# A change to a kernel

A Trainium2 kernel in Tile for eight cores. Each change is traced through the code before it is run; then its result is given, and at the end why.

## The inputs

From the reference program:

~~~python
kernel_name = 'mk_seq_preln_d2_jaxref_r8_fc35a2'
~~~

The reference program's inputs, by name, type and shape, before any split over the cores:

~~~text
L0_attn_x: bfloat16 [16, 256, 256]
L0_attn_wq: bfloat16 [256, 256]
L0_attn_wk: bfloat16 [256, 256]
L0_attn_wv: bfloat16 [256, 256]
L0_attn_wo: bfloat16 [256, 256]
L0_ffn_w_gate_up: bfloat16 [2048, 256]
L0_ffn_w_down: bfloat16 [256, 1024]
L1_attn_Wq: bfloat16 [256, 256]
L1_attn_bq: bfloat16 [256]
L1_attn_Wk: bfloat16 [256, 64]
L1_attn_bk: bfloat16 [64]
L1_attn_Wv: bfloat16 [256, 64]
L1_attn_bv: bfloat16 [64]
L1_attn_Wo: bfloat16 [64, 256]
L1_attn_bo: bfloat16 [256]
L1_ffn_Wg: bfloat16 [8, 256]
L1_ffn_W1: bfloat16 [8, 176, 256]
L1_ffn_W2: bfloat16 [8, 176, 256]
L1_ffn_W3: bfloat16 [8, 256, 176]
~~~

## The kernel

This version passes the check below.

~~~python
from contextlib import nullcontext
import numpy as np
import ml_dtypes
from concourse import bass, mybir
F32 = mybir.dt.float32
BF16 = mybir.dt.bfloat16
ALU = mybir.AluOpType
ACTF = mybir.ActivationFunctionType
AX = mybir.AxisListType
LAG = 1
LO, HI = 1e-30, 1e30
WARM = 13
FILL = (12, 8, 0)
KEEP = 0
SPLIT = 5
HEAD = 3
TANH = set()
KDT = F32
def input_shard_spec():
    return {"L0_attn_x": (("core_a", "core_b", "hbm"), None, None)}
def _consts():
    ident = np.eye(128)
    r = np.arange(128)
    dup = ((r[:, None] // 32 == r[None, :] // 32) & (r[:, None] % 16 == r[None, :] % 16)).astype(np.float64)
    inv = 1.0 / 10000.0 ** (np.arange(8) * 2.0 / 16)
    ang = np.arange(256)[None, :] * inv[r % 8][:, None]
    rr = (r % 32)[:, None]
    cs = np.where(rr < 16, np.cos(ang), np.where(rr < 24, -np.sin(ang), np.sin(ang)))
    mneg = np.where(r[None, :] <= r[:, None], 0.0, -30000.0)
    c1 = np.concatenate([ident, dup, cs, mneg], axis=1)
    sel8 = np.zeros((8, 128))
    for i in range(128):
        sel8[i // 16, i] = 0.5
    ones = np.ones((8, 256))
    c2 = np.concatenate([sel8, ones], axis=1)
    return c1.astype(ml_dtypes.bfloat16), c2.astype(ml_dtypes.bfloat16)
def kernel(tc, ins, outs):
    nc = tc.nc
    out = outs[0]
    c1_np, c2_np = _consts()
    c1_d = nc.inline_tensor(c1_np, name="kc1")
    c2_d = nc.inline_tensor(c2_np, name="kc2")
    V, S, G, T = nc.vector, nc.scalar, nc.gpsimd, nc.tensor
    with tc.sbuf_pool(name="w", bufs=1) as wp, tc.sbuf_pool(name="a", bufs=5) as ap, \
            tc.sbuf_pool(name="h", bufs=2) as hp, \
            tc.psum_pool(name="pa", bufs=2) as pa_, tc.psum_pool(name="pc", bufs=1) as pc:
        kept = {}
        def keep_(shape, dt, name):
            if name not in kept:
                kept[name] = wp.tile(shape, dt, name=name)
            return kept[name]
        def wt_(s, shape, dt=F32):
            return pc.tile(shape, dt, name=f"w{s}")
        def st_(s, shape, dt=F32):
            return pa_.tile(shape, dt, name=f"s{s}")
        def acc_(s, shape):
            return pc.tile(shape, F32, name=f"acc{s}")
        xin = [keep_([128, 2, 256], BF16, name=f"xin{s}") for s in range(2)]
        def load(name, shape, src, eng):
            t = keep_(shape, BF16, name=name)
            eng.dma_start(out=t[:], in_=src)
            return t
        def load_w(key, cols, eng):
            return load("w_" + key, [128, 2, cols], ins[key].rearrange("(k p) c -> p k c", p=128), eng)
        xsrc = lambda s: ins["L0_attn_x"][s].rearrange("(t p) d -> p t d", p=128)
        nc.sync.dma_start(out=xin[0][:], in_=xsrc(0))
        wq = load_w("L0_attn_wq", 256, nc.scalar)
        nc.sync.dma_start(out=xin[1][:], in_=xsrc(1))
        wk = load_w("L0_attn_wk", 256, nc.scalar)
        wv = load_w("L0_attn_wv", 256, nc.sync)
        c1 = load("c1", [128, 640], c1_d[:, :], nc.scalar)
        wo = load_w("L0_attn_wo", 256, nc.sync)
        ident = c1[:, 0:128]
        dup = c1[:, 128:256]
        cs = c1[:, 256:512]
        mneg = c1[:, 512:640]
        wz = keep_([128, 512], BF16, name="wz")
        V.memset(wz[:], 0.0)
        wd = keep_([128, 1], F32, name="wd")
        S.activation(out=wd[:], in_=wz[:, 0:1], func=ACTF.Exp)
        pz = acc_(1, [128, 512])
        for _ in range(WARM):
            T.matmul(pz[:], wz[:, 0:128], wz[:], start=True, stop=True)
        nhalf = keep_([128, 2], F32, name="nhalf")
        G.memset(nhalf[:], -0.5)
        vaug = []
        for s in range(2):
            a = keep_([128, 2, 16, 17], BF16, name=f"va0_{s}")
            G.memset(a[:, :, :, 16:17], 1.0)
            b = keep_([128, 2, 4, 17], BF16, name=f"va1_{s}")
            G.memset(b[:, :, :, 16:17], 1.0)
            vaug.append((a, b))
        ones = keep_([128, 128], BF16, name="ones")
        G.memset(ones[:], 1.0)
        nms = []
        for s in range(2):
            nms.append([])
            for i in range(2):
                t = keep_([128, 2, 128], BF16, name=f"nm{s}{i}")
                G.memset(t[:], 0.0)
                nms[s].append(t)
        def pad_l0(w, name):
            t = keep_([128, 2, 4, 128], BF16, name=name)
            tv = t[:].rearrange("p k g (j r) -> p (k g j) r", r=32)
            nv = w[:].rearrange("p k (h i) -> p (k h) i", i=16)
            V.tensor_copy(out=tv[:, :, 0:16], in_=nv)
            V.tensor_copy(out=tv[:, :, 16:24], in_=nv[:, :, 8:16])
            V.tensor_copy(out=tv[:, :, 24:32], in_=nv[:, :, 0:8])
            return t
        W = {}
        def prep0():
            W["q0"] = pad_l0(wq, "wqp")
            W["k0"] = pad_l0(wk, "wkp")
        def prep_ffn():
            W["guT"] = keep_([128, 2, 2048], BF16, name="wguT")
            nc.sync.dma_start_transpose(out=W["guT"][:], in_=ins["L0_ffn_w_gate_up"][:, :])
            W["dT"] = keep_([128, 8, 256], BF16, name="wdT")
            nc.sync.dma_start_transpose(out=W["dT"][:], in_=ins["L0_ffn_w_down"][:, :])
        def prep_l1_loads():
            W["l1q"] = load_w("L1_attn_Wq", 256, nc.sync)
            W["l1k"] = load_w("L1_attn_Wk", 64, nc.sync)
            W["l1v"] = load_w("L1_attn_Wv", 64, nc.sync)
            W["l1o"] = load("l1o", [64, 256], ins["L1_attn_Wo"][:, :], nc.sync)
            bias = keep_([1, 640], BF16, name="bias")
            for key, lo, n in (("bq", 0, 256), ("bk", 256, 64), ("bo", 384, 256)):
                nc.sync.dma_start(out=bias[0:1, lo:lo + n], in_=ins["L1_attn_" + key][None, :])
            W["bias"] = bias
            W["bvc"] = load("bvc", [64, 1], ins["L1_attn_bv"][:, None], nc.sync)
            W["wg8"] = load("wg8", [8, 256], ins["L1_ffn_Wg"][:, :], nc.sync)
        def prep_w3_loads():
            w3n = keep_([128, 2, 8, 176], BF16, name="w3n")
            for k in range(2):
                nc.sync.dma_start(out=w3n[:, k], in_=ins["L1_ffn_W3"][:, k * 128:(k + 1) * 128, :].rearrange("e d h -> d e h"))
            W["w3n"] = w3n
        def prep_moe_loads():
            for i in (1, 2):
                W[f"w{i}T"] = keep_([128, 2, 1408], BF16, name=f"w{i}T")
                nc.sync.dma_start_transpose(out=W[f"w{i}T"][:], in_=ins[f"L1_ffn_W{i}"].rearrange("e h d -> (e h) d"))
        def prep_w3():
            w3p = keep_([128, 2, 11, 8, 16], BF16, name="w3p")
            W["w3T"] = keep_([128, 11, 256], BF16, name="w3T")
            for k in range(2):
                for e in range(0, 8, 2):
                    cp = G.tensor_copy if (k, e) < (1, 4) else V.tensor_copy
                    if (k, e) == (1, 4):
                        while ("rope", 0, 2) not in W:
                            yield 0.3
                    with tc.issue_after(W["rope", 0, 2].ins) if (k, e) >= (1, 4) else nullcontext():
                      cp(out=w3p[:, k, :, e:e + 2].rearrange("p c e q -> p e c q"),
                         in_=W["w3n"][:, k, e:e + 2].rearrange("p e (q c) -> p e c q", q=16))
                nc.sync.dma_start_transpose(out=W["w3T"][:, :, k * 128:(k + 1) * 128], in_=w3p[:, k].rearrange("p c e q -> p (c e q)"))
        def prep_moe():
            yield 0
            W["wgT"] = keep_([128, 2, 8], BF16, name="wgT")
            pg = wt_(1, [128, 2, 256], BF16)
            for k in range(2):
                T.transpose(pg[:, k, 0:8], W["wg8"][:, k * 128:(k + 1) * 128], ident[0:8, 0:8])
            V.tensor_copy(out=W["wgT"][:], in_=pg[:, :, 0:8])
            pw = wt_(1, [128, 8])
            for k in range(2):
                T.matmul(pw[:], ones[:], W["wgT"][:, k, :], start=(k == 0), stop=(k == 1))
            W["wsum"] = keep_([128, 8], F32, name="wsum")
            V.tensor_copy(out=W["wsum"][:], in_=pw[:])
        def make_idf():
            W["idf"] = keep_([128, 128], F32, name="idf")
            with tc.issue_after(W["pow"].ins):
                G.tensor_copy(out=W["idf"][:], in_=ident)
        def pad_l1(src, dst, f=1.0):
            sv = src.rearrange("p h (i a) -> p h a i", a=2)
            d0 = dst[:, :, 0:16].rearrange("p h (a i) -> p h a i", a=2)
            for o, i in ((d0, sv), (dst[:, :, 16:24], sv[:, :, 1, :]), (dst[:, :, 24:32], sv[:, :, 0, :])):
                if f == 1.0:
                    G.tensor_copy(out=o, in_=i)
                else:
                    G.tensor_scalar_mul(o, i, f)
        def gsum(src, n, P, name):
            v = src.rearrange("p h (g d) -> p h g d", g=4)
            a = keep_([P, n, 16], F32, name=name + "a")
            b = keep_([P, n, 16], F32, name=name + "b")
            G.tensor_add(out=a[:], in0=v[:, :, 0, :], in1=v[:, :, 1, :])
            G.tensor_add(out=b[:], in0=v[:, :, 2, :], in1=v[:, :, 3, :])
            G.tensor_add(out=a[:], in0=a[:], in1=b[:])
            return a
        def prep_l1():
            l1qs = gsum(W["l1q"][:].rearrange("p k (h c) -> p (k h) c", c=64), 8, 128, "l1qs")
            W["q1"] = keep_([128, 2, 128], BF16, name="l1qp")
            pad_l1(l1qs[:], W["q1"][:].rearrange("p k (h r) -> p (k h) r", r=32), 0.25)
            yield 1
            W["k1"] = keep_([128, 2, 128], BF16, name="l1kp")
            pad_l1(W["l1k"][:].rearrange("p k (h c) -> p (k h) c", c=16), W["k1"][:].rearrange("p k (h r) -> p (k h) r", r=32))
            yield 1
            bias = W["bias"]
            bqs = gsum(bias[0:1, 0:256].rearrange("p (h c) -> p h c", c=64), 4, 1, "bqs")
            W["bq"] = keep_([1, 128], BF16, name="bqp")
            pad_l1(bqs[:], W["bq"][:].rearrange("p (h r) -> p h r", r=32), 0.25)
            yield 1
            W["bk"] = keep_([1, 128], BF16, name="bkp")
            pad_l1(bias[0:1, 256:320].rearrange("p (h c) -> p h c", c=16), W["bk"][:].rearrange("p (h r) -> p h r", r=32))
            bvr = keep_([64, 128], BF16, name="bvr")
            G.tensor_copy(out=bvr[:], in_=W["bvc"][:].to_broadcast([64, 128]))
            yield 1
            one = W["c2"][0:1, 128:384]
            pb = wt_(1, [128, 2])
            T.matmul(pb[:, 0:1], W["bq"][0:1, :], one[:, 0:1], start=True, stop=True)
            T.matmul(pb[:, 1:2], W["bk"][0:1, :], one[:, 0:1], start=True, stop=True)
            W["bcol"] = keep_([128, 2], F32, name="bcol")
            V.tensor_copy(out=W["bcol"][:], in_=pb[:])
            pcv = wt_(1, [128, 256])
            T.matmul(pcv[:], bvr[:], W["l1o"][:], start=True, stop=False)
            T.matmul(pcv[:], one[:, 0:128], bias[0:1, 384:640], start=False, stop=True)
            W["cvec"] = keep_([128, 256], F32, name="cvec")
            V.tensor_copy(out=W["cvec"][:], in_=pcv[:])
        wo_mm = {}
        def fill(s, n, after):
            if n:
                pz = acc_(s, [128, 512])
                with tc.issue_after(after.ins):
                    for _ in range(n):
                        T.matmul(pz[:, 0:256], wz[:, 0:128], wz[:, 0:256], start=True, stop=True)
        def resid_stats(res, parts, x, stats, keep=None):
            lst = [ap.tile([128, 6], F32, name=f"lnst{t}") for t in range(2)]
            lve = [ap.tile([128, 1], F32, name=f"lnve{t}") for t in range(2)]
            lmv = keep[0:2] if keep else [ap.tile([128, 2], F32, name=f"lnmv{t}") for t in range(2)]
            lrs = keep[2:4] if keep else [ap.tile([128, 1], F32, name=f"lnrs{t}") for t in range(2)]
            for t in range(2):
                if parts is not None:
                    V.tensor_add(out=res[:, t, :], in0=parts[t], in1=x[:, t, :])
                V.bn_stats(out=lst[t][:], in_=res[:, t, :])
            for t in range(2):
                V.bn_aggr(out=lmv[t][:], in_=lst[t][:])
                V.tensor_scalar_add(lve[t][:], lmv[t][:, 1:2], 1e-5)
                W["pow"] = G.tensor_tensor(out=lrs[t][:], in0=lve[t][:], in1=nhalf[:, 0:1], op=ALU.pow)
            stats[:] = list(zip(lmv, lrs))
        def transp(s, src, name):
            ps = wt_(s, [128, 2, 256], BF16)
            for t in range(2):
                for k in range(2):
                    T.transpose(ps[:, k, t * 128:(t + 1) * 128], src[:, t, k * 128:(k + 1) * 128], ident)
            dst = ap.tile([128, 2, 256], BF16, name=name, bufs=2)
            acts[s] = S.copy(out=dst[:], in_=ps[:])
            return dst
        def layernorm_T(s, x, st, xnT=None):
            xn = ap.tile([128, 2, 256], BF16, name="xn")
            ps = wt_(s, [128, 2, 256], BF16)
            xnT = ap.tile([128, 2, 256], BF16, name="xnT") if xnT is None else xnT
            for t in range(2):
                mv, rs = st[t]
                V.tensor_scalar(xn[:, t, :], x[:, t, :], mv[:, 0:1], rs[:, 0:1], ALU.subtract, ALU.mult)
                for k in range(2):
                    T.transpose(ps[:, k, t * 128:(t + 1) * 128], xn[:, t, k * 128:(k + 1) * 128], ident)
                S.copy(out=xnT[:, :, t * 128:(t + 1) * 128], in_=ps[:, :, t * 128:(t + 1) * 128])
            return xnT
        BLK = ((0, 0, 0), (128, 128, 0), (256, 128, 128))
        acts, count = {}, {}
        def preload(func, key=None):
            if key is not None:
                count[key] = count.get(key, 0) + 1
                if count[key] % 2:
                    return
            d = ap.tile([128, 1], F32, name="wd2")
            with tc.issue_after(acts[0].ins), tc.issue_after(acts[1].ins):
                S.activation(out=d[:], in_=wz[:, 0:1], func=func)
        def heads1(s, st, va, at):
            qk, kd, _ = st
            po = acc_(s, [128, 2, 4, 17])
            ps, pt = {}, {}
            def score(h):
                r0 = h * 32
                p = ps[h] = st_(s, [128, 384])
                for _ in range(KEEP):
                    T.matmul(p[:], wz[:, 0:128], wz[:, 0:384], start=True, stop=True)
                for lo, n, q0 in ((0, 128, 0), (128, 256, 128)):
                    T.matmul(p[:, lo:lo + n], qk[r0:r0 + 32, 0, q0:q0 + 128], kd[r0:r0 + 32, 0:n],
                             start=(lo == 0), stop=False, skip_group_check=True)
                for lo in (0, 256):
                    T.matmul(p[:, lo:lo + 128], ident, mneg, start=False, stop=True, skip_group_check=True)
            def soft(h):
                p = ps[h]
                nm = [ap.tile([128, 1], F32, name=f"nm{s}{t}") for t in range(2)]
                e = pt[h] = ap.tile([128, 384], BF16, name=f"pt{s}")
                for t, lo, n in ((0, 0, 128), (1, 128, 256)):
                    V.tensor_reduce(out=nm[t][:], in_=p[:, lo:lo + n], axis=AX.X, op=ALU.max, negate=True)
                for t, lo, n in ((0, 0, 128), (1, 128, 256)):
                    acts[s] = S.activation(out=e[:, lo:lo + n], in_=p[:, lo:lo + n], func=ACTF.Exp, bias=nm[t][:])
            def value(h):
                pp = wt_(s, [128, 384], BF16)
                for lo in (0, 128, 256):
                    T.transpose(pp[:, lo:lo + 128], pt[h][:, lo:lo + 128], ident)
                e = ap.tile([128, 384], BF16, name=f"ptT{s}")
                if h in (1, 3):
                    V.tensor_copy(out=e[:], in_=pp[:])
                else:
                    S.copy(out=e[:], in_=pp[:])
                T.matmul(po[:, 0, h, :], e[:, 0:128], va[:, 0, h, :], start=True, stop=True)
                T.matmul(po[:, 1, h, :], e[:, 128:256], va[:, 0, h, :], start=True, stop=False)
                T.matmul(po[:, 1, h, :], e[:, 256:384], va[:, 1, h, :], start=False, stop=True)
            score(0)
            yield 0.5
            score(1)
            for h in range(4):
                soft(h)
                yield 0.5
                if h + 2 < 4:
                    score(h + 2)
                value(h)
                yield 0.5
            rec = ap.tile([128, 2, 4], F32, name="rec1")
            V.reciprocal(rec[:], po[:, :, :, 16])
            V.tensor_mul(out=at[:, :, 0:64].rearrange("p t (h c) -> p t h c", c=16), in0=po[:, :, :, 0:16],
                         in1=rec[:, :, :, None].to_broadcast([128, 2, 4, 16]))
        def attention(x, s, l1, res, ln, use_max=True):
            nh = 4 if l1 else 16
            ng = nh // 4
            va = vaug[s][1 if l1 else 0]
            xnT = layernorm_T(s, x, ln)
            yield 4
            st = {}
            def front_a(g):
                pqk = wt_(s, [128, 2, 256])
                for i, w in enumerate((W["q1"], W["k1"]) if l1 else (W["q0"], W["k0"])):
                    for k in range(2):
                        lw = w[:, k, :] if l1 else w[:, k, g, :]
                        T.matmul(pqk[:, i, :], lw, xnT[:, k, :], start=(k == 0), stop=(k == 1))
                qk = ap.tile([128, 2, 256], BF16, name=f"qk{s}")
                if l1:
                    for i in (1, 0):
                        V.scalar_tensor_tensor(qk[:, i, :], pqk[:, i, :], W["bcol"][:, i:i + 1], cs, ALU.add, ALU.mult)
                else:
                    W["rope", s, g] = V.tensor_mul(out=qk[:], in0=pqk[:], in1=cs[:, None, :].to_broadcast([128, 2, 256]))
                st[g] = [qk, None, None]
            def front_b(g):
                pkd = wt_(s, [128, 256], KDT)
                T.matmul(pkd[:], dup, st[g][0][:, 1, :], start=True, stop=True)
                kd = ap.tile([128, 256], BF16, name=f"kd{s}")
                V.tensor_copy(out=kd[:], in_=pkd[:])
                st[g][1] = kd
            def rowmax(g):
                qk, kd, _ = st[g]
                nm = nms[s][g % 2]
                for j in range(4):
                    r0 = j * 32
                    pm = st_(s, [128, 384])
                    for lo, q0, k0 in BLK:
                        T.matmul(pm[:, lo:lo + 128], qk[r0:r0 + 32, 0, q0:q0 + 128], kd[r0:r0 + 32, k0:k0 + 128],
                                 start=(lo == 0), stop=(lo == 128), skip_group_check=True)
                    for lo in (0, 256):
                        T.matmul(pm[:, lo:lo + 128], ident, mneg, start=False, stop=True, skip_group_check=True)
                    V.tensor_reduce(out=nm[:, 0, r0:r0 + 1], in_=pm[:, 0:128], axis=AX.X, op=ALU.max, negate=True)
                    V.tensor_reduce(out=nm[:, 1, r0:r0 + 1], in_=pm[:, 128:384], axis=AX.X, op=ALU.max, negate=True)
                    yield 0.6
                pnm = wt_(s, [128, 256], BF16)
                for t in range(2):
                    T.transpose(pnm[:, t * 128:(t + 1) * 128], nm[:, t, :], ident)
                nmT = ap.tile([128, 256], BF16, name=f"nmT{s}")
                V.tensor_copy(out=nmT[:], in_=pnm[:])
                st[g][2] = nmT
            at = ap.tile([128, 2, 256], BF16, name="at", bufs=2)
            def scores(g, j):
                qk, kd, nmT = st[g]
                ps = []
                for jj in (j, j + 1):
                    ps.append(st_(s, [128, 384]))
                for lo, n, kc in ((0, 256, 0), (256, 128, 1)):
                    q0 = 256 - n
                    for i in range(2):
                        r0 = (j + i) * 32
                        T.matmul(ps[i][:, lo:lo + n], kd[r0:r0 + 32, kc * 128:(kc + 1) * 128], qk[r0:r0 + 32, 0, q0:256],
                                 start=(lo == 0), stop=not use_max, skip_group_check=True)
                    if use_max:
                        for i in range(2):
                            r0 = (j + i) * 32
                            T.matmul(ps[i][:, lo:lo + n], ones[r0:r0 + 32, :], nmT[r0:r0 + 32, q0:256], start=False, stop=True, skip_group_check=True)
                pts = []
                for i in range(2):
                    pt = ap.tile([128, 384], BF16, name=f"pt{s}")
                    acts[s] = S.activation(out=pt[:], in_=ps[i][:], func=ACTF.Exp, scale=0.25)
                    dv = pt[:].rearrange("p (c q) -> p c q", q=128)[:, 0:3:2, :]
                    G.affine_select(out=dv, in_=dv, pattern=[[0, 2], [1, 128]], compare_op=ALU.is_ge, fill=0.0, base=0, channel_multiplier=-1)
                    pts.append(pt)
                st[g, j] = pts
            def values(g, j):
                for i in range(2):
                    h = g * 4 + j + i
                    pt = st[g, j][i]
                    if h % 8 == 0:
                        st["po"] = acc_(s, [128, 2, 8, 17])
                    po = st["po"]
                    T.matmul(po[:, 0, h % 8, :], pt[:, 0:128], va[:, 0, h, :], start=True, stop=True)
                    T.matmul(po[:, 1, h % 8, :], pt[:, 128:256], va[:, 0, h, :], start=True, stop=False)
                    T.matmul(po[:, 1, h % 8, :], pt[:, 256:384], va[:, 1, h, :], start=False, stop=True)
                if h % 8 == 7 or h == nh - 1:
                    norm(h // 8)
            def norm(hb):
                n = min(8, nh)
                po = st["po"]
                rec = recs[s][:, hb] if not l1 else ap.tile([128, 2, 8], F32, name="rec")
                V.reciprocal(rec[:, :, 0:n], po[:, :, 0:n, 16])
                V.tensor_mul(out=at[:, :, hb * 128:hb * 128 + n * 16].rearrange("p t (h c) -> p t h c", c=16), in0=po[:, :, 0:n, 0:16],
                             in1=rec[:, :, 0:n, None].to_broadcast([128, 2, n, 16]))
            front_a(0)
            yield 1
            front_b(0)
            pv = wt_(s, [128, 2, 256])
            for t in range(2):
                o = pv[:, t, 0:nh * 16]
                for k in range(2):
                    T.matmul(o, xnT[:, k, t * 128:(t + 1) * 128], (W["l1v"] if l1 else wv)[:, k, :], start=(k == 0), stop=(k == 1))
            S.copy(out=va[:, :, :, 0:16], in_=pv[:, :, 0:nh * 16].rearrange("p t (h c) -> p t h c", c=16))
            yield 1
            if l1:
                yield from heads1(s, st[0], va, at)
            prev = None
            for g in range(0 if l1 else ng):
                if use_max:
                    yield from rowmax(g)
                for j in (0, 2):
                    scores(g, j)
                    yield 0.5
                    if g + 1 < ng:
                        (front_a if j == 0 else front_b)(g + 1)
                        yield 0.5
                    if prev is not None:
                        values(*prev)
                        yield 0.5
                    prev = (g, j)
            if not l1:
                values(*prev)
            pw = None
            if not l1:
                aT = transp(s, at, "aT")
                pw = wt_(s, [128, 2, 256])
                for t in range(2):
                    for k in range(2):
                        mm = T.matmul(pw[:, t, :], aT[:, k, t * 128:(t + 1) * 128], wo[:, k, :], start=(k == 0), stop=(k == 1))
            else:
                xb = ap.tile([128, 2, 256], F32, name="xb", bufs=2)
                with tc.issue_after(W["pow"].ins):
                    for t in range(2):
                        G.tensor_add(out=xb[:, t, :], in0=x[:, t, :], in1=W["cvec"][:])
                pa = wt_(s, [64, 256], BF16)
                for t in range(2):
                    T.transpose(pa[:, t * 128:(t + 1) * 128], at[:, t, 0:64], ident)
                aT = ap.tile([64, 256], BF16, name="aT1")
                acts[s] = S.copy(out=aT[:], in_=pa[:])
                pw = wt_(s, [128, 2, 256])
                for t in range(2):
                    mm = T.matmul(pw[:, t, :], aT[:, t * 128:(t + 1) * 128], W["l1o"][:], start=True, stop=True)
                x = xb
            resid_stats(res, [pw[:, t, :] for t in range(2)], x, ln)
            wo_mm[s] = mm
            preload(ACTF.Silu, "a1" if l1 else "a0")
            yield 3
        def up(s, c, lg, lu, xnT, name):
            pb = (wt_ if c % 3 == 2 and (name == "hh" or c >= 8) else st_)(s, [128, 2, 256])
            for i, lw in enumerate((lg, lu)):
                for k in range(2):
                    T.matmul(pb[:, i, :], lw(k), xnT[:, k, :], start=(k == 0), stop=(k == 1))
            a = ap.tile([128, 256], F32, name="sg")
            h = (hp.tile([128, 256], BF16, name=f"hm{c}") if name == "hm" else hh[s][c] if c < HEAD else ap.tile([128, 256], BF16, name=name))
            if (s, name) in TANH:
                th = ap.tile([128, 256], F32, name="th")
                S.activation(out=th[:], in_=pb[:, 0, :], func=ACTF.Tanh, scale=0.5)
                V.scalar_tensor_tensor(a[:], th[:], 1.0, pb[:, 0, :], ALU.add, ALU.mult)
                V.scalar_tensor_tensor(h[:], a[:], 0.5, pb[:, 1, :], ALU.mult, ALU.mult)
            else:
                acts[s] = S.activation(out=a[:], in_=pb[:, 0, :], func=ACTF.Silu)
                W[name, s] = V.tensor_mul(out=h[:], in0=pb[:, 1, :], in1=a[:])
            return h
        def down(acc, h, w, first, last):
            for t in range(2):
                r = T.matmul(acc[:, t * 256:(t + 1) * 256], h[:, t * 128:(t + 1) * 128], w, start=(first and t == 0), stop=last, skip_group_check=True)
            return r
        def ffn_chunk(s, c):
            return up(s, c, lambda k: W["guT"][:, k, c * 128:(c + 1) * 128], lambda k: W["guT"][:, k, 1024 + c * 128:1024 + (c + 1) * 128], xnf[s], "hh")
        def ffn_head(x, s, ln, use_max):
            layernorm_T(s, x, ln, xnf[s])
            if s == 1 and not use_max:
                fill(s, FILL[0], wo_mm[s])
            yield 4
            for c in range(HEAD):
                hs[s].append(ffn_chunk(s, c))
                yield 1
        def ffn_tail(x, s, res, ln, prep):
            acc = acc_(s, [128, 512])
            for c in range(HEAD, 8):
                hs[s].append(ffn_chunk(s, c))
                yield 1
                if c - HEAD < 4:
                    with tc.issue_after(W["hh", s].ins), (tc.issue_after(W["pow"].ins) if W["pow"] else nullcontext()):
                        next(prep, None)
                for n in range(max(0, c - 3) if c > HEAD else 0, c - 2):
                    down(acc, hs[s][n], W["dT"][:, n, :], n == 0, False)
            for c in range(5, 8):
                mm = down(acc, hs[s][c], W["dT"][:, c, :], False, c == 7)
            resid_stats(res, [acc[:, t * 256:(t + 1) * 256] for t in range(2)], x, ln)
            if s == 1:
                fill(s, FILL[2], mm)
            with tc.issue_after(W["hh", s].ins), tc.issue_after(W["pow"].ins), tc.issue_after(mm.ins):
                for _ in prep:
                    pass
            yield 3
        def moe(x, s, res, st):
            xh = ap.tile([128, 2, 256], BF16, name="xh", bufs=2)
            xl = ap.tile([128, 2, 256], BF16, name="xl", bufs=2)
            pxT = st_(s, [128, 2, 256])
            for t in range(2):
                c = slice(t * 128, (t + 1) * 128)
                for k in range(2):
                    T.transpose(pxT[:, k, c], x[:, t, k * 128:(k + 1) * 128], W["idf"][:])
                S.copy(out=xh[:, :, c], in_=pxT[:, :, c])
                V.tensor_sub(out=xl[:, :, c], in0=pxT[:, :, c], in1=xh[:, :, c])
            xnT = layernorm_T(s, x, st)
            if s == 1:
                fill(s, FILL[1], wo_mm[s])
            yield 4
            gate = {}
            def gating():
                pgs = wt_(s, [128, 2, 8])
                for t in range(2):
                    for n, (src, k) in enumerate(((xh, 0), (xh, 1), (xl, 0), (xl, 1))):
                        T.matmul(pgs[:, t, :], src[:, k, t * 128:(t + 1) * 128], W["wgT"][:, k, :], start=(n == 0), stop=(n == 3))
                sc = ap.tile([128, 2, 8], F32, name="sc")
                m8 = ap.tile([128, 2, 8], F32, name="m8")
                e8 = ap.tile([128, 2, 8], F32, name="e8")
                ge = ap.tile([128, 2, 8], F32, name="ge")
                for t in range(2):
                    mv, rs = st[t]
                    V.scalar_tensor_tensor(sc[:, t, :], W["wsum"][:], mv[:, 0:1], pgs[:, t, :], ALU.mult, ALU.subtract)
                    V.tensor_scalar(sc[:, t, :], sc[:, t, :], rs[:, 0:1], -1.0, ALU.mult, ALU.mult)
                for t in range(2):
                    V.max(out=m8[:, t, :], in_=sc[:, t, :])
                mh = ap.tile([128, 2, 1], F32, name="mh")
                V.tensor_add(out=mh[:], in0=m8[:, :, 0:1], in1=m8[:, :, 1:2])
                V.tensor_tensor(out=ge[:], in0=sc[:], in1=m8[:, :, 1:2].to_broadcast([128, 2, 8]), op=ALU.is_ge)
                for t in range(2):
                    V.scalar_tensor_tensor(e8[:, t, :], mh[:, t, :].to_broadcast([128, 8]), -0.5, sc[:, t, :], ALU.mult, ALU.add)
                S.activation(out=e8[:], in_=e8[:], func=ACTF.Tanh)
                yield 1
                wt = ap.tile([128, 2, 8], BF16, name="wt")
                V.scalar_tensor_tensor(wt[:], e8[:], 1.0, ge[:], ALU.add, ALU.mult)
                pwt = wt_(s, [8, 256], BF16)
                for t in range(2):
                    T.transpose(pwt[:, t * 128:(t + 1) * 128], wt[:, t, :], ident)
                wT = ap.tile([8, 256], BF16, name="wT")
                V.tensor_copy(out=wT[:], in_=pwt[:])
                pwb = wt_(s, [128, 256])
                T.matmul(pwb[:], W["c2"][:, 0:128], wT[:], start=True, stop=True)
                wb = ap.tile([128, 256], BF16, name="wb")
                S.copy(out=wb[:], in_=pwb[:])
                gate["wb"] = wb
            hs = []
            w1v = [W[n][:].rearrange("p k (m c) -> p k c m", c=11) for n in ("w1T", "w2T")]
            acc = acc_(s, [128, 512])
            gt_ = gating()
            done = 0
            for c in range(11):
                hs.append(up(s, c, lambda k: w1v[0][:, k, c], lambda k: w1v[1][:, k, c], xnT, "hm"))
                yield 1
                for _ in range(2):
                    if next(gt_, None) is not None:
                        yield 0.5
                if "wb" in gate:
                    while (done <= c - 2 or c == 10) and done < (11 if s == 0 else SPLIT):
                        h2 = ap.tile([128, 256], BF16, name="h2")
                        (V if done in (0, 1, 9, 10) else G).tensor_mul(out=h2[:], in0=hs[done][:], in1=gate["wb"][:])
                        down(acc, h2, W["w3T"][:, done, :], done == 0, done == 10)
                        done += 1
                        yield 0.3
            h2s = {}
            for t in range(2):
                for n in range(done, 11):
                    if t == 0:
                        h2s[n] = hp.tile([128, 256], BF16, name=f"h2_{n}", bufs=1)
                        (V if n >= 8 else G).tensor_mul(out=h2s[n][:], in0=hs[n][:], in1=gate["wb"][:])
                    T.matmul(acc[:, t * 256:(t + 1) * 256], h2s[n][:, t * 128:(t + 1) * 128], W["w3T"][:, n, :], start=False, stop=(n == 10), skip_group_check=True)
                V.tensor_add(out=res[:, t, :], in0=acc[:, t * 256:(t + 1) * 256], in1=x[:, t, :])
                if s == 1:
                    send(1 + t, every[1][t], res[:, t, :])
            if s == 0:
                send(0, every[0], res[:].rearrange("p t d -> p (t d)"))
            yield 2
        recs = [keep_([128, 2, 2, 8], F32, name=f"recs{s}") for s in range(2)]
        xnf = [keep_([128, 2, 256], BF16, name=f"xnf{s}") for s in range(2)]
        hh = [[keep_([128, 256], BF16, name=f"hh{s}{c}") for c in range(HEAD)] for s in range(2)]
        hs = [[], []]
        def layer0(s, use_max):
            ln = []
            hs[s].clear()
            resid_stats(xs[s][0], None, None, ln)
            if s == 0 and not use_max:
                prep0()
            yield from attention(xs[s][0], s, False, xs[s][1], ln, use_max)
            if s == 1 and not use_max:
                W["safe"] = count_safe()
            yield from ffn_head(xs[s][1], s, ln, use_max)
        def tail0(s):
            yield from ffn_tail(xs[s][1], s, xs[s][2], lns[s], (prep_l1, prep_moe)[s]())
        def layer1(s):
            yield from attention(xs[s][2], s, True, xs[s][3], lns[s])
            for cost in moe(xs[s][3], s, mine[s], lns[s]):
                yield cost * (0.1 if s == 0 else 1.0)
        lns = [[], []]
        def count_safe():
            ok = []
            for s in range(2):
                r = recs[s][:].rearrange("p b t h -> p (b t h)")
                ge = ap.tile([128, 32], F32, name="okge")
                V.tensor_scalar(ge[:], r, LO, None, ALU.is_ge)
                o = ap.tile([128, 32], BF16, name="ok")
                V.scalar_tensor_tensor(o[:], r, HI, ge[:], ALU.is_le, ALU.mult)
                ok.append(o)
            pk = st_(1, [1, 64])
            for s in range(2):
                T.matmul(pk[:, s * 32:s * 32 + 32], ones[:, 0:1], ok[s][:], start=True, stop=True)
            tot = keep_([1, 1], F32, name="oktot")
            V.tensor_reduce(out=tot[:], in_=pk[:], axis=AX.X, op=ALU.add)
            n = keep_([1, 1], mybir.dt.int32, name="okn")
            V.tensor_copy(out=n[:], in_=tot[:])
            return n
        def prep_chain():
            W["c2"] = load("c2", [8, 384], c2_d[:, :], nc.sync)
            prep_w3_loads()
            yield 0
            make_idf()
            with tc.issue_after(W["pow"].ins):
                yield from prep_w3()
            prep_ffn()
            prep_l1_loads()
            prep_moe_loads()
        mine = [keep_([128, 2, 256], BF16, name=f"mine{s}") for s in range(2)]
        every = [keep_([128, 8, 512], BF16, name="every0"), [keep_([128, 8, 256], BF16, name=f"every1{t}") for t in range(2)]]
        xs = [[xin[s]] + [keep_([128, 2, 256], F32, name=f"x{i}_{s}") for i in (1, 2, 3)] for s in range(2)]
        groups = [list(range(8))]
        def advance(live, until):
            while live:
                e = min(live, key=lambda e: e[0])
                try:
                    e[0] += next(e[1])
                except StopIteration:
                    live.remove(e)
                    if e[2] == until:
                        return
        ov = out[:, :, :].rearrange("(r s) (t p) d -> s p r t d", s=2, p=128)
        cc = None
        def send(i, dst, src):
            cc.remote_dma_broadcast_einops(dst[:], src, remote_sem=cc.sems[i], repeat="R p f -> S p R f")
            cc.wait_inc(cc.sems[i], 16, acquire=[dst[:]])
            if i == 0:
                for r in range(0, 8, 2):
                    nc.sync.dma_start(out=ov[0, :, r], in_=dst[:, r, :].rearrange("p (t d) -> p t d", t=2))
                    nc.sync.dma_start(out=ov[0, :, r + 1], in_=dst[:, r + 1, :].rearrange("p (t d) -> p t d", t=2))
            else:
                for r in range(0, 8, 2):
                    eng = nc.sync if r % 4 == 0 else nc.scalar
                    eng.dma_start(out=ov[1, :, r:r + 2, i - 1], in_=dst[:, r:r + 2, :])
        live = [[0.0, layer0(0, False), 0], [LAG, layer0(1, False), 1], [7.0, prep_chain(), 2]]
        advance(live, -1)
        safe = nc.values_load(W["safe"][0:1, 0:1], min_val=0, max_val=8192)
        last = (dict(acts), dict(W), dict(wo_mm), [list(h) for h in hs], [list(l) for l in lns])
        def rest():
            W["pow"] = None
            advance([[0.0, tail0(0), 0], [LAG, tail0(1), 1]], -1)
            preload(ACTF.Exp)
            advance([[0.0, layer1(0), 0], [LAG, layer1(1), 1]], -1)
        gt = keep_([128, 2], BF16, name="gt")
        with tc.issue_after(W["pow"].ins):
            gate_ins = G.tensor_copy(out=gt[:], in_=W["w3T"][:, 10, 127:129])
        tc.hold_ready_signals(groups, gate_ins.ins)
        with tc.collective(replica_groups=groups, shared_outs=[every[0][:], every[1][0][:], every[1][1][:]], sems=3) as cc:
            with tc.If(safe >= 8192, preferred_fallthrough_block=True) as cmp:
                rest()
            with cmp.Else():
                for d, k in zip((acts, W, wo_mm), last):
                    d.clear()
                    d.update(k)
                for i in range(2):
                    lns[i].clear()
                advance([[0.0, layer0(0, True), 0], [LAG, layer0(1, True), 1]], -1)
                rest()
~~~

## The check

Each version is built for the chip and then run in the instruction-level simulator with its race detector on. The run must end, and the outputs must be finite and agree with the reference within bounds. A version can fail by a data race, a semaphore race, a deadlock, NaN or inf, wrong values, a read of memory that it has not written, or a refusal by the build. The simulator fills memory that was never written with NaN and refuses most reads of bytes that still belong to an earlier tile. Tile gives a tile its slot at its first write; tiles of one tag take their slots in the order in which the code first writes them, while other ready work may be reordered; a deadlock over slots is found when the kernel is built.

## Change 1, to the kernel above

~~~diff
--- before.py
+++ after.py
@@ -12,7 +12,8 @@
 WARM = 13
 FILL = (12, 8, 0)
 KEEP = 0
-SPLIT = 5
+SPLIT = 6
+ACCB = ((2, 5), ())
 HEAD = 3
 TANH = set()
 KDT = F32
@@ -217,20 +218,20 @@
                 with tc.issue_after(after.ins):
                     for _ in range(n):
                         T.matmul(pz[:, 0:256], wz[:, 0:128], wz[:, 0:256], start=True, stop=True)
-        def resid_stats(res, parts, x, stats, keep=None):
+        def resid_stats(res, parts, x, stats):
             lst = [ap.tile([128, 6], F32, name=f"lnst{t}") for t in range(2)]
-            lve = [ap.tile([128, 1], F32, name=f"lnve{t}") for t in range(2)]
-            lmv = keep[0:2] if keep else [ap.tile([128, 2], F32, name=f"lnmv{t}") for t in range(2)]
-            lrs = keep[2:4] if keep else [ap.tile([128, 1], F32, name=f"lnrs{t}") for t in range(2)]
+            lve = ap.tile([128, 2], F32, name="lnve")
+            lmv = ap.tile([128, 2, 2], F32, name="lnmv")
+            lrs = ap.tile([128, 2], F32, name="lnrs")
             for t in range(2):
                 if parts is not None:
                     V.tensor_add(out=res[:, t, :], in0=parts[t], in1=x[:, t, :])
                 V.bn_stats(out=lst[t][:], in_=res[:, t, :])
             for t in range(2):
-                V.bn_aggr(out=lmv[t][:], in_=lst[t][:])
-                V.tensor_scalar_add(lve[t][:], lmv[t][:, 1:2], 1e-5)
-                W["pow"] = G.tensor_tensor(out=lrs[t][:], in0=lve[t][:], in1=nhalf[:, 0:1], op=ALU.pow)
-            stats[:] = list(zip(lmv, lrs))
+                V.bn_aggr(out=lmv[:, t, :], in_=lst[t][:])
+            V.tensor_scalar_add(lve[:], lmv[:, :, 1], 1e-5)
+            W["pow"] = G.tensor_tensor(out=lrs[:], in0=lve[:], in1=nhalf[:], op=ALU.pow)
+            stats[:] = [(lmv[:, t, :], lrs[:, t:t + 1]) for t in range(2)]
         def transp(s, src, name):
             ps = wt_(s, [128, 2, 256], BF16)
             for t in range(2):
@@ -290,7 +291,7 @@
                 if h in (1, 3):
                     V.tensor_copy(out=e[:], in_=pp[:])
                 else:
-                    S.copy(out=e[:], in_=pp[:])
+                    acts[s] = S.copy(out=e[:], in_=pp[:])
                 T.matmul(po[:, 0, h, :], e[:, 0:128], va[:, 0, h, :], start=True, stop=True)
                 T.matmul(po[:, 1, h, :], e[:, 128:256], va[:, 0, h, :], start=True, stop=False)
                 T.matmul(po[:, 1, h, :], e[:, 256:384], va[:, 1, h, :], start=False, stop=True)
@@ -313,6 +314,11 @@
             ng = nh // 4
             va = vaug[s][1 if l1 else 0]
             xnT = layernorm_T(s, x, ln)
+            if l1:
+                xb = ap.tile([128, 2, 256], F32, name="xb", bufs=2)
+                with tc.issue_after(W["pow"].ins):
+                    for t in range(2):
+                        G.tensor_add(out=xb[:, t, :], in0=x[:, t, :], in1=W["cvec"][:])
             yield 4
             st = {}
             def front_a(g):
@@ -400,7 +406,7 @@
             front_a(0)
             yield 1
             front_b(0)
-            pv = wt_(s, [128, 2, 256])
+            pv = (st_ if l1 else wt_)(s, [128, 2, 256])
             for t in range(2):
                 o = pv[:, t, 0:nh * 16]
                 for k in range(2):
@@ -433,15 +439,11 @@
                     for k in range(2):
                         mm = T.matmul(pw[:, t, :], aT[:, k, t * 128:(t + 1) * 128], wo[:, k, :], start=(k == 0), stop=(k == 1))
             else:
-                xb = ap.tile([128, 2, 256], F32, name="xb", bufs=2)
-                with tc.issue_after(W["pow"].ins):
-                    for t in range(2):
-                        G.tensor_add(out=xb[:, t, :], in0=x[:, t, :], in1=W["cvec"][:])
                 pa = wt_(s, [64, 256], BF16)
                 for t in range(2):
                     T.transpose(pa[:, t * 128:(t + 1) * 128], at[:, t, 0:64], ident)
                 aT = ap.tile([64, 256], BF16, name="aT1")
-                acts[s] = S.copy(out=aT[:], in_=pa[:])
+                V.tensor_copy(out=aT[:], in_=pa[:])
                 pw = wt_(s, [128, 2, 256])
                 for t in range(2):
                     mm = T.matmul(pw[:, t, :], aT[:, t * 128:(t + 1) * 128], W["l1o"][:], start=True, stop=True)
@@ -451,7 +453,7 @@
             preload(ACTF.Silu, "a1" if l1 else "a0")
             yield 3
         def up(s, c, lg, lu, xnT, name):
-            pb = (wt_ if c % 3 == 2 and (name == "hh" or c >= 8) else st_)(s, [128, 2, 256])
+            pb = (acc_ if name == "hm" and c in ACCB[s] else wt_ if c % 3 == 2 and (name == "hh" or c >= 8) else st_)(s, [128, 2, 256])
             for i, lw in enumerate((lg, lu)):
                 for k in range(2):
                     T.matmul(pb[:, i, :], lw(k), xnT[:, k, :], start=(k == 0), stop=(k == 1))
@@ -515,7 +517,7 @@
             yield 4
             gate = {}
             def gating():
-                pgs = wt_(s, [128, 2, 8])
+                pgs = acc_(s, [128, 2, 8])
                 for t in range(2):
                     for n, (src, k) in enumerate(((xh, 0), (xh, 1), (xl, 0), (xl, 1))):
                         T.matmul(pgs[:, t, :], src[:, k, t * 128:(t + 1) * 128], W["wgT"][:, k, :], start=(n == 0), stop=(n == 3))
@@ -527,6 +529,7 @@
                     mv, rs = st[t]
                     V.scalar_tensor_tensor(sc[:, t, :], W["wsum"][:], mv[:, 0:1], pgs[:, t, :], ALU.mult, ALU.subtract)
                     V.tensor_scalar(sc[:, t, :], sc[:, t, :], rs[:, 0:1], -1.0, ALU.mult, ALU.mult)
+                yield None
                 for t in range(2):
                     V.max(out=m8[:, t, :], in_=sc[:, t, :])
                 mh = ap.tile([128, 2, 1], F32, name="mh")
@@ -550,30 +553,53 @@
                 gate["wb"] = wb
             hs = []
             w1v = [W[n][:].rearrange("p k (m c) -> p k c m", c=11) for n in ("w1T", "w2T")]
-            acc = acc_(s, [128, 512])
             gt_ = gating()
-            done = 0
-            for c in range(11):
+            next(gt_)
+            acc = []
+            def downs(n, h2, ts):
+                if not acc:
+                    a = acc_(s, [128, 512])
+                    b = acc_(0, [128, 512]) if s == 1 else None
+                    acc.extend((a[:, 0:256], b[:, 0:256] if b is not None else a[:, 256:512]))
+                for t in ts:
+                    T.matmul(acc[t], h2, W["w3T"][:, n, :], start=(n == 0 and (t == 0 or s == 1)), stop=(n == 10), skip_group_check=True)
+            done, full = 0, (11 if s == 0 else SPLIT)
+            for c in range(full):
                 hs.append(up(s, c, lambda k: w1v[0][:, k, c], lambda k: w1v[1][:, k, c], xnT, "hm"))
                 yield 1
                 for _ in range(2):
                     if next(gt_, None) is not None:
                         yield 0.5
+                if c == full - 1:
+                    for _ in gt_:
+                        yield 0.5
                 if "wb" in gate:
-                    while (done <= c - 2 or c == 10) and done < (11 if s == 0 else SPLIT):
+                    while (done <= c - 2 or c == full - 1) and done < full:
                         h2 = ap.tile([128, 256], BF16, name="h2")
                         (V if done in (0, 1, 9, 10) else G).tensor_mul(out=h2[:], in0=hs[done][:], in1=gate["wb"][:])
-                        down(acc, h2, W["w3T"][:, done, :], done == 0, done == 10)
+                        for t in range(2):
+                            downs(done, h2[:, t * 128:(t + 1) * 128], (t,))
                         done += 1
                         yield 0.3
-            h2s = {}
             for t in range(2):
-                for n in range(done, 11):
-                    if t == 0:
-                        h2s[n] = hp.tile([128, 256], BF16, name=f"h2_{n}", bufs=1)
-                        (V if n >= 8 else G).tensor_mul(out=h2s[n][:], in0=hs[n][:], in1=gate["wb"][:])
-                    T.matmul(acc[:, t * 256:(t + 1) * 256], h2s[n][:, t * 128:(t + 1) * 128], W["w3T"][:, n, :], start=False, stop=(n == 10), skip_group_check=True)
-                V.tensor_add(out=res[:, t, :], in0=acc[:, t * 256:(t + 1) * 256], in1=x[:, t, :])
+                q, hq = slice(t * 128, (t + 1) * 128), []
+                for c in range(full, 11):
+                    pb = (wt_ if c % 3 == 2 else st_)(s, [128, 2, 128])
+                    for i in range(2):
+                        for k in range(2):
+                            T.matmul(pb[:, i, :], w1v[i][:, k, c], xnT[:, k, q], start=(k == 0), stop=(k == 1))
+                    a = ap.tile([128, 128], F32, name="sgq")
+                    S.activation(out=a[:], in_=pb[:, 0, :], func=ACTF.Silu)
+                    h = ap.tile([128, 128], BF16, name="hq")
+                    V.tensor_mul(out=h[:], in0=pb[:, 1, :], in1=a[:])
+                    h2 = ap.tile([128, 128], BF16, name="h2q")
+                    V.tensor_mul(out=h2[:], in0=h[:], in1=gate["wb"][:, q])
+                    hq.append(h2)
+                    if c >= full + 2:
+                        downs(c - 2, hq[c - 2 - full][:], (t,))
+                for c in (9, 10) if full < 11 else ():
+                    downs(c, hq[c - full][:], (t,))
+                V.tensor_add(out=res[:, t, :], in0=acc[t], in1=x[:, t, :])
                 if s == 1:
                     send(1 + t, every[1][t], res[:, t, :])
             if s == 0:
~~~

### Trace

1. The hunks, in order.
 - Constants: `SPLIT` goes 5 to 6, and the new `ACCB = ((2, 5), ())` is added.
 - `resid_stats`: per-t tiles `lnve`, `lnmv`, `lnrs` become one tile each ([128,2], [128,2,2], [128,2]). There is one `tensor_scalar_add` and one pow on GpSimd.
 - `value`: `acts[s]` now also records the `S.copy`.
 - `attention`: the `xb` add moves up to just after `layernorm_T`. `pv` in layer 1 takes tag `s{s}`. The `aT1` copy goes to VectorE.
 - `up`: for "hm" and `c in ACCB[s]`, the PSUM tile takes tag `acc{s}`.
 - `gating`: `pgs` takes `acc{s}`, and a `yield None` is added.
 - `moe`: `acc` is made lazily in `downs`, and stream 1 adds a second half from `acc0`. The loop runs to `full`, and the remaining chunks are done in halves with new tags `sgq`, `hq`, `h2q`.

2. PSUM tags. `pc` has `bufs=1` with `w0`, `w1`, `acc0`, `acc1`; `pa_` has `bufs=2` with `s0`, `s1`. That is 4 + 4 = 8 banks of 2 KiB, so all eight are taken. Each `acc_(s, ...)` call uses `name=f"acc{s}"`, so all of them share one slot per s. A second tile of `acc0` can be written first only when every access to the earlier one is done.

3. `resid_stats`. `bn_aggr` writes `lmv[:, t, :]` for t = 0 and 1, and then `lmv[:, :, 1]` is [128,2], matching `lve` and `lrs`. `nhalf` is [128,2] and filled with -0.5 by `G.memset(nhalf[:], -0.5)`. All operands of the pow are in SBUF, so GpSimd may read them. The consumers unpack `mv, rs = st[t]` and slice `mv[:, 0:1]`, `rs[:, 0:1]`; the list supplies `lmv[:, t, :]` and `lrs[:, t:t + 1]`, which fit. Nothing passes `keep` any more; every printed call has four arguments.

4. The moved `xb`. Does `cvec` exist by then? `prep_l1` is run to its end by `for _ in prep` in `ffn_tail` for s = 0, and `rest()` finishes both tails before `layer1`, so `V.tensor_copy(out=W["cvec"][:], in_=pcv[:])` comes first. `x` is `xs[s][2]`, written by the previous `resid_stats`. Two streams use two slots of `xb`, one each, read at the end of attention.

5. `pv` in layer 1 takes an `s{s}` slot between `front_b` and `score(0)`. Its only reader is the `S.copy` to `va`, after which it is free; `score(0)` takes the other slot and `score(1)` can wait for that copy, which depends on nothing later. `aT1` copied by VectorE from PSUM to SBUF is allowed. `acts[s]` after `heads1` is still the last Exp or a copy, and the order in `preload` only needs a ScalarE instruction.

6. Gating, trip by trip. `next(gt_)` before the loop writes `pgs` into `acc{s}`, reads it in `scalar_tensor_tensor`, and stops at `yield None`. In the loop at c = 0, the first of the two `next(gt_, None)` calls runs to `yield 1`, returns 1, and gives `yield 0.5`. The second runs to the end of `gating`, passes `gate["wb"] = wb`, and returns the default None. So "wb" is in `gate` already at c = 0.

7. Stream 0, `full = 11`.
 - c = 0, 1: `up` uses `s0`. The condition `done <= c - 2` is 0 <= -2, then 0 <= -1, so nothing is done.
 - c = 2: `c in ACCB[0]`, so `pb` is an `acc0` tile. It is read by Silu and `tensor_mul`, and then is free. After that, 0 <= 0 holds, and `downs(0, ...)` makes `a = acc_(0, [128, 512])`, which becomes `acc`. Its first write is the matmul with n = 0.
 - c = 3, 4: chunks 1 and 2 are added into `acc`.
 - c = 5: `up` is called again with `c in ACCB[0]`, so `pb = acc_(0, [128, 2, 256])`, a further tile of `acc0`.

8. Can that third tile get a slot? The live `acc` tile is still to be written by `downs` for n = 3 to 10 and read by `V.tensor_add(out=res[:, t, :], in0=acc[t], ...)` for t = 0, 1. Its release depends on all of these. Among them is n = 5, whose `h2` comes from `hs[5]`, which is the `h` that `up(0, 5)` computes from that same `pb`. So `pb` of chunk 5 waits for the release of `acc`, and the release waits for chunk 5.

9. Could reordering break the circle? The first writes of one tag keep the code's order: `acc` is first written at c = 2 and `pb` at c = 5, so `pb` cannot take the slot before `acc`. The code has written n = 0 to 2 into `acc` beforehand. No other slot of `acc0` exists. The dependence does not rest on engine timing; it holds in both the `If` and the `Else` branch, since both call `rest()`.

10. Stream 1's `acc0`. `b = acc_(0, ...)` is made at stream 1's first `downs`. Stream 0's moe costs are scaled by 0.1, in total about 2.1, while stream 1 starts 1 later and yields 4 before its chunks. So stream 0 is traced to its end before stream 1's `downs`, and `b` follows the last read of stream 0's `acc`. No second circle appears there. With `ACCB[1] = ()`, stream 1 has no chunk in `acc1`.

11. The halves for stream 1. c runs 6 to 10, giving five `h2q` tiles for five slots. In `pb`, each `start` clears has_written bits of the whole bank, but group i = 0 is complete by then, which the Trainium skill allows: bits are cleared, data stays. In `downs`, s = 1 uses `start` on both banks at n = 0.

12. Weighing. The statistics, `xb`, `pv`, gating and half-chunk changes close. The slot cycle of step 8 is certain on every schedule and is met when the kernel is built, before any value is computed. The forecast is a deadlock over the single `acc0` slot, between stream 0's accumulator and its chunk 5.

Verdict before the run: it deadlocks (chance of passing: 4 in 100).

### Result

The version deadlocked.

~~~text
concourse.bass_interp.DeadlockException: Deadlock detected!
Tile s0_1533 (needed by I-1534, InstMatmult from kernel.py::459) is waiting for a slot of tag 's0' (without tag= or offset=, a tile's tag is its name) of pool 'pa' (bufs=2); all of that tag's slots are held by s0_1494, s0_1507.
Tile acc0_1481 (needed by I-1482, InstMatmult from kernel.py::459) is waiting for a slot of tag 'acc0' (without tag= or offset=, a tile's tag is its name) of pool 'pc' (bufs=1); all of that tag's slots are held by acc0_1421.
Tile s1_1633 (needed by I-1634, InstMatmult from kernel.py::459) is waiting for a slot of tag 's1' (without tag= or offset=, a tile's tag is its name) of pool 'pa' (bufs=2); all of that tag's slots are held by s1_1596, s1_1624.
Tile w1_1784 (needed by I-1785, InstMatmult from kernel.py::590) is waiting for a slot of tag 'w1' (without tag= or offset=, a tile's tag is its name) of pool 'pc' (bufs=1); all of that tag's slots are held by w1_1717.
If the tiles on a line above must be live at the same time, raise bufs= for their tag or give some of them another tag.
Core 0, ins I-1483, InstMatmult from kernel.py::459 deadlocked waiting for instruction I-1482, InstMatmult from kernel.py::459 to start in instruction I-1483
Core 0, ins I-1484, InstMatmult from kernel.py::459 deadlocked waiting for instruction I-1483, InstMatmult from kernel.py::459 to start in instruction I-1484
Core 0, ins I-1488, InstActivation from kernel.py::468 deadlocked waiting for instruction I-1483, InstMatmult from kernel.py::459 to complete in instruction I-1488
Core 0, ins I-1488, InstActivation from kernel.py::468 deadlocked waiting for instruction I-1485, InstMatmult from kernel.py::459 to complete in instruction I-1488
Core 0, ins I-1489, InstTensorTensor from kernel.py::469 deadlocked waiting for instruction I-1485, InstMatmult from kernel.py::459 to complete in instruction I-1489
[cut]
~~~

## Trying a fix

Step 8 found this fault: acc0_1481 is chunk 5's `pb`, and its holder acc0_1421 is the live `acc`. Recounted, the s0, s1 and w1 lines are later chunks queued behind it, likely through the ordered tag `sg`. Only chunks traced before `downs(0)` may borrow `acc0`; 2 may.

~~~diff
--- before.py
+++ after.py
@@ -14,5 +14,5 @@
 KEEP = 0
 SPLIT = 6
-ACCB = ((2, 5), ())
+ACCB = ((2,), ())
 HEAD = 3
 TANH = set()
~~~

Chunk 5 of stream 0 returns to the two `s0` slots, as before the change, while chunk 2 still finishes with `acc0` before `acc` is first written. Stream 1's `b` follows stream 0's last read. No tile, byte or bank is added. The remaining risk is a fault hidden behind the deadlock, in the half chunks, the merged statistics or the early `xb`; the recount finds none. Chance of passing: 86 in 100.

The patched version passed the check.

The run confirms that dropping chunk 5 from `ACCB` breaks the circle and that the deadlock hid no second fault that the check can see; the patched version was not run on a chip. It cures the fault at its source. It gives up one of the two chunk tiles that the change moved to `acc0`; by the code, chunk 0 or 1 could borrow it instead, which no run tested. The `sg` link was a likely reading only, and no hunk was tested alone.

## Why change 1 failed

The rule is the stated one on slots: tiles of one tag are first written in code order, and a slot passes on only when every access to the earlier tile is done. In the earlier passing kernel no chunk used an `acc` tag, so no chunk could wait for the accumulator that still needed it, and the same `done <= c - 2` was safe.

On a chip. The build stops while the instructions are being ordered, so no program exists and nothing reaches a chip.

The trace in hindsight. Steps 7 to 9 decided it. Step 6's count, "wb" present at c = 0, recounts correctly, and it is what lets n = 0 open `acc` at c = 2. Step 10's total, about 2.1, recounts as 2.08 (20.8 times 0.1).

The first run settles the slot question of step 8. The patched version supports the closings of steps 3 to 6, 10 and 11 as far as the simulator checks them. The trace named no second fault, and none showed.

To carry over. When temporary tiles are moved onto the tag of a long-lived accumulator with `bufs=1`, find the loop trip of the accumulator's first write. Then check that none of the accumulator's remaining writes and reads depends on a later tile of that tag, for example through its data or through the slots of another tag. A later tile on which none of them depends only waits for the slot.
